# A change to a kernel

A Trainium2 kernel in raw Bass. Each change is traced through the code before it is run; then its result is given, and at the end why.

## The inputs

From the reference program:

~~~python
kernel_name = 'mk_decoder_preln_d1_seqx_r4_2eb16f'
~~~

The reference program's inputs, by name, type and shape:

~~~text
x: float32 [4, 512, 1024]
ctx_1024: float32 [4, 64, 256]
mask_SxS2_ff0: float32 [512, 64]
L0_attn_Wq: float32 [1024, 1024]
L0_attn_bq: float32 [1024]
L0_attn_Wk: float32 [512, 1024]
L0_attn_bk: float32 [512]
L0_attn_Wv: float32 [512, 1024]
L0_attn_bv: float32 [512]
L0_ffn_gate_q: int32 [3584, 1024]
L0_ffn_gate_absmax: float32 [57344]
L0_ffn_up_q: int32 [3584, 1024]
L0_ffn_up_absmax: float32 [57344]
L0_ffn_down_q: int32 [1024, 3584]
L0_ffn_down_absmax: float32 [57344]
~~~

## The kernel

This version passes the check below. Parts that the changes do not touch are left out, as marked.

~~~python
import math
import numpy as np
import concourse.bass as bass
from concourse import mybir
from collections import namedtuple
from contextlib import ExitStack
FP32 = mybir.dt.float32
FP16 = mybir.dt.float16
BF16 = mybir.dt.bfloat16
INT32 = mybir.dt.int32
ALU = mybir.AluOpType
ACT = mybir.ActivationFunctionType
AX_X = mybir.AxisListType.X
B, T, C = 4, 512, 1024
H, KV, D = 32, 16, 32
TC, KVX = 64, 8
M = 3584
P = 128
CT = C // P
QT = T // P
RT = B * QT
UNITS = KV // 4
PAIRS = 4
CHUNKS = 5
MC = M // P
GROUPS = MC // 2
HALF = 512
# ... lines 28 to 44 left out
    view = words if dt == FP32 else words.bitcast(dt)
    names = "abcde"[:len(shape) - 1]
    return view.rearrange(f"p ({' '.join(names)}) -> p {' '.join(names)}", **dict(zip(names, shape[1:])))
class Memory:
# ... lines 49 to 55 stand in the diff
            self.taken += words
            return shaped(arena[:, self.taken - words:self.taken], shape, dt)
        self.x2T = carve([P, 2, CT, P], FP16)
        self.s32 = carve([P, 2, HALF], FP32)
        self.o32 = carve([P, 2, QT, 2, D], FP32)
        self.k_raw = carve([P, KVX, TC], FP32)
        self.k_cut = carve([P, 2, KVX, TC], FP16)
        self.p_h = carve([P, 2, CHUNKS, HALF], FP16)
        self.kx_h = carve([P, KVX, 4 * TC], FP16)
        self.kx_l = carve([P, KVX, 4 * TC], FP16)
        self.ox32 = carve([P, 2, 8, D], FP32)
        self.v_raw = carve([P, KVX, D], FP32)
# ... lines 68 to 82 stand in the diff
        self.ident_b = sb("ident_b", [P, P], BF16)
        self.mask_qk = sb("mask_qk", [P, P], BF16)
        self.mask_kq = sb("mask_kq", [P, P], BF16)
        small = sb("small", [P, 3 * UNITS + 3], FP32)
        self.bias_qk = small[:, 0:3 * UNITS].rearrange("p (u k) -> p u k", k=3)
        self.minus_half, self.above, self.below = [small[:, 3 * UNITS + n:3 * UNITS + n + 1] for n in range(3)]
        self.vx_l = sb("vx_l", [P, KVX, 2 * (D + 1)], FP16)
        self.x_unit = sb("x_unit", [P, 2, QT, 2, P], FP32)
        self.x_row = sb("x_row", [P, 2, C], FP32)
        self.xT = sb("xT", [P, QT, 2, CT, P], FP16)
        self.x1T = sb("x1T", [P, 2, CT, P], FP16)
        self.xn = sb("xn", [P, 2, C], FP32)
# ... lines 95 to 100 stand in the diff
        self.bank = [self.ps[:, i, :] for i in range(8)]
        units = [self.x_unit[:, n, :, :, :].rearrange("p q a r -> p (q a r)") for n in range(2)]
        self.last_row = [self.x_row[:, 0, :]] + units + [self.x_row[:, 1, :]]
        self.feed_homes(arena)
    def feed_homes(self, arena):
        def flat(buf, dims):
            return buf[:].rearrange(f"p {dims} -> p ({dims})")
        def pieces(buf, size):
            return [buf[:, at:at + size] for at in range(0, buf.shape[1], size)]
# ... lines 110 to 114 left out
        p_h, p_l = [[buf[:, b, 1:CHUNKS, :].rearrange("p k n -> p (k n)").bitcast(FP32) for b in range(2)]
                    for buf in (self.p_h, self.p_l)]
        unit = [self.x_unit[:, n, :, :, :].rearrange("p q a r -> p (q a r)") for n in range(2)]
        block = 2 * KT * HALF
# ... lines 119 to 122 left out
        self.fx1 = arena[:, 0:4 * strip].bitcast(FP16).rearrange("p (j m a c n) -> p j m a c n", j=4, m=7, a=2, c=KT)
        self.copies = x1T.bitcast(FP32).rearrange("p (n t) -> p n t", n=2)
        self.sums = [[self.proj32[:, n, :] for n in range(2)] + pieces(nat, HALF),
                     pieces(k_rows.bitcast(FP32), HALF) + [q_rows[:, 14 * HALF:16 * HALF].bitcast(FP32)]]
        units = pieces(q_rows, 2 * HALF) + pieces(k_rows, 2 * HALF) + pieces(x1T, 2 * HALF)
        self.fw = [[at.rearrange("p (a n) -> p a n", a=2) for at in units[7 * n:7 * n + 7]] for n in range(2)]
        self.codes = flat(self.proj32, "a t").bitcast(INT32).rearrange("p (a t) -> p a t", a=2)
        self.scales = nat[:, 0:2 * HALF].rearrange("p (a t) -> p a t", a=2)
        held = pieces(w_l[:, 3 * block:4 * block].bitcast(FP32), HALF) + [nat[:, 2 * HALF:3 * HALF]]
        self.line_first, self.line = held + [p_l[1][:, 0:HALF]], held + [self.p32[:, 2, :]]
        self.quarter_first = pieces(p_h[0], HALF) + pieces(p_h[1], HALF)
        self.quarter = pieces(xT[:, block:2 * block].bitcast(FP32), HALF)
        self.w_sum_first, self.w_sum = pieces(p_l[0], HALF), [self.p32[:, n, :] for n in range(2)]
        self.c32 = self.x_row[:, 0, :].rearrange("p (n t) -> p n t", n=2)
        self.h32 = pieces(xT[:, 0:block].bitcast(FP32), HALF) + pieces(unit[0], HALF) + pieces(unit[1], HALF)
        self.h_box = flat(self.xn, "n c")[:, 0:3 * HALF].bitcast(FP16).rearrange("p (s q a n) -> p s q a n", s=3, q=4, a=2)
        self.quarter_early = flat(self.xn, "n c")[:, 3 * HALF:4 * HALF]
        self.down = [self.x_row[:, 1, :].bitcast(FP16)] + pieces(q_rows[:, 0:4 * C], 2 * C) + pieces(w_h, 2 * C) \
# ... lines 141 to 144 left out
        self.y = [arena[:, C * r:C * r + C] for r in range(14)] + [xT[:, 0:block].bitcast(FP32)[:, C * r:C * r + C]
                                                                    for r in range(2)]
class Feed:
# ... lines 148 to 160 left out
    SUM_OF = {M2: (0, 1, ALU.add), M1: (2, 1, ALU.add), M6: (0, 2, ALU.subtract), M5: (2, 3, ALU.add),
              M7: (3, 1, ALU.subtract)}
# ... lines 163 to 168 left out
    def __init__(self, nc, ctx, t, dram):
        def sb(name, shape, dt):
            return ctx.enter_context(nc.sbuf_tensor(name, shape, dt))
        def sem(name):
# ... lines 173 to 179 stand in the diff
        self.pair_stat = sem("pair_stat")
        self.pair_root = sem("pair_root")
        self.pair_xn = sem("pair_xn")
        self.pair_turned = sem("pair_turned")
# ... lines 184 to 219 left out
        for which in range(1 if j >= self.SET else 2):
            src = self.dram["x2"][2 * (j // 4) + which, P * (j % 4):P * (j % 4) + P, :]
            sp.dma_start(self.row(j, which), src).then_inc(self.pair_loaded[j % 2], 16)
    def stat(self, dve, j, last_ready=None):
        dve.wait_ge(self.pair_loaded[j % 2], 32 * (j // 2 + 1) if j < self.SET else 64 + 16 * ((j - self.SET) // 2 + 1))
        for which in range(2):
# ... lines 226 to 228 left out
            for half in range(2):
                self.nc.vector.bn_stats(self.stats[:, which, half, :], row[:, HALF * half:HALF * half + HALF])\
# ... lines 231 to 241 left out
    def normal(self, dve, j):
# ... lines 243 to 245 left out
        for which in range(2):
            row = self.row(j, which)
            self.nc.vector.tensor_scalar(row, row, self.mean_var[:, j % 2, which, 0:1],
                                         self.rstd[:, j % 2, which:which + 1], ALU.subtract, ALU.mult)\
                .then_inc(self.pair_xn, 1)
    def turn(self, pe, j, phase):
# ... lines 252 to 258 left out
        for dst, (which, half) in zip(self.turned_banks(j), (((0, 0), (1, 1)), ((1, 0), (0, 1)))[phase]):
            for c in range(self.KT):
                at = P * (self.KT * half + c)
                mm = self.nc.tensor.transpose(self.t.bank[dst][:, P * c:P * c + P], self.row(j, which)[:, at:at + P],
                                              self.t.ident[:, :])
            mm.then_inc(self.pair_turned, 1)
# ... lines 265 to 302 left out
        at = [self.down_tile(d) for d in range(len(self.EARLY))]
        return at.index(t) if t in at else None
# ... lines 305 to 371 left out
    def subtract(self, dve, t):
# ... lines 373 to 413 left out
    def cut_low(self, pool, k, m):
        pool.wait_ge(self.w_high, 7 * k + self.CUT_AT[m] + 1)
        self.nc.gpsimd.tensor_tensor(self.t.fw[k % 2][m][:, 1, :], self.w_source(k, m), self.t.fw[k % 2][m][:, 0, :],
                                     ALU.subtract).then_inc(self.w_low, 1)
Rest = namedtuple("Rest", "banks_free arena_free scores_done scores_turned row_done")
def attention(nc, ctx, block, t, feed, dram):
    def sb(name, shape, dt):
        return ctx.enter_context(nc.sbuf_tensor(name, shape, dt))
# ... lines 422 to 438 left out
    p32 = t.p32
    p_h = t.p_h
    p_l = t.p_l
# ... lines 442 to 457 left out
    bank = t.bank
    S_BANK, PROJ_BANK, T_BANK, O_BANK, XO_BANK = 0, 2, 4, 6, 7
    MAX_COL = 264
    S_OF, T_OF = (0, 0, 1, 0, 1), (0, 1, 0, 1, 1)
    XS_OF, XT_OF = 1, 0
    zeroed = sem("zeroed")
    selected = sem("selected")
# ... lines 465 to 497 left out
    v_low = sem("v_low")
# ... lines 499 to 502 left out
    max_out = sem("max_out")
    max_stacked = [sem(f"max_stacked{i}") for i in range(2)]
    t_scored = sem("t_scored")
    t_exp = sem("t_exp")
    p_high = sem("p_high")
    p_low = sem("p_low")
    o_done = sem("o_done")
    o_recip = sem("o_recip")
    o_read = sem("o_read")
# ... lines 512 to 525 left out
    NP = UNITS * PAIRS
    NS = B * NP
    NU = B * UNITS
    NX = QT * 4
# ... lines 530 to 538 stand in the diff
        return kind_in(s - 1) if k == 0 else None
    def v_cut_in(s):
        for u in ((s + 2) // 4, (s + 3) // 4):
            if 0 <= u < NU and s == PAIRS * u - 2:
# ... lines 543 to 566 left out
    def turn_bank(s):
        return T_BANK + 1 if s == TO - 1 else PROJ_BANK + 1 - s % 2
# ... lines 569 to 580 left out
    LS_BANK, LT_BANK, LO_BANK, LN_BANK = 0, 5, 4, 1
# ... lines 582 to 610 left out
    def t_place(hh, kt, qt):
        if kt == 0:
            return hh, P * qt
        if kt == 1:
            return 2 + hh, P + P * (qt - 1)
        if kt == 2:
            return 4, 256 * hh + P * (qt - 2)
        return 2 + hh, 0
    @block.sync
    def _(sp):
# ... lines 621 to 646 left out
        def store_x1(u):
            sp.wait_ge(o_added, PAIRS * (u + 1))
# ... lines 649 to 676 left out
        def stack_rows(u, kind):
            if kind == 0 and u >= 2:
                sp.wait_ge(t_scored, CHUNKS * PAIRS * (u - 1))
# ... lines 680 to 689 left out
        def stack_max(m):
            u, half = m // 2, m % 2
            sp.wait_ge(max_out, m + 1)
# ... lines 693 to 792 left out
        for s in range(0, TO):
            step(s)
            if s == NS + 1:
# ... lines 796 to 809 left out
        for j in range(2):
            rows, cols = slice(TC * j, TC * j + TC), slice((D + 1) * j, (D + 1) * j + D)
            sp.dma_start(t.vx_last[rows, :, cols], dram["ctx_v"][B - 1, :, :].rearrange("t (g d) -> t g d", d=D))\
# ... lines 813 to 836 left out
    def _(pool):
# ... lines 838 to 841 left out
        def low_part(f):
            n, k = f // CHUNKS, f % CHUNKS
            pool.wait_ge(p_high, f + 1)
            nc.gpsimd.tensor_tensor(p_l[:, n % 2, k, :], p32[:, f % 3, :], p_h[:, n % 2, k, :],
                                    ALU.subtract).then_inc(p_low, 1)
        def add_pair(n):
            u, j = n // PAIRS, n % PAIRS
            if j == 0:
                pool.wait_ge(x_loaded[u % 2], 16 * QT * (u // 2 + 1))
            pool.wait_ge(o_read, n + 1)
            x = x_unit[:, u % 2, :, :, D * j:D * j + D]
            nc.gpsimd.tensor_tensor(x, o32[:, n % 2, :, :, :], x, ALU.add).then_inc(o_added, 1)
        def shift(x, s):
            pool.wait_ge(x_topped, x + 1)
            s = s.rearrange("p (a t) -> p a t", t=TC)
            nc.gpsimd.tensor_tensor(s, s, s_top[:, x % 4, :].unsqueeze(2).broadcast_to([P, 8, TC]), ALU.subtract)\
# ... lines 858 to 860 left out
            pool.wait_ge(x_read, x + 1)
            cols = row[:, 8 * D * (n % 4):8 * D * (n % 4 + 1)]
            nc.gpsimd.tensor_tensor(cols, ox32[:, x % 2, :, :].rearrange("p a d -> p (a d)"), cols, ALU.add)\
                .then_inc(x_added, 1)
# ... lines 865 to 885 stand in the diff
                add_cross(y, x_row[:, x1_slot(y % NX // 4), :])
            pair_lows(s, 1)
        def pair_lows(s, at):
            for j, lows in ((pair_in(s - 2), ((5, 6), ())), (pair_in(s - 1), ((2, 3), (4,))), (pair_in(s), ((), (0, 1)))):
# ... lines 890 to 892 left out
        def first_weights(n):
            if n in (3, 5, 7, 9):
                if n == 3:
                    pool.wait_ge(o_done, NS)
# ... lines 897 to 908 left out
        pool.wait_ge(zeroed, 4)
        nc.gpsimd.affine_select(out=t.ident[:, :], in_=t.ident[:, :], compare_op=ALU.not_equal, fill=1.0, base=0,
                                pattern=[[-1, P]], channel_multiplier=1).then_inc(selected, 1)
# ... lines 912 to 918 stand in the diff
        nc.gpsimd.affine_select(out=t.ident_b[:, :], in_=t.ident_b[:, :], compare_op=ALU.not_equal, fill=1.0,
                                base=0, pattern=[[-1, P]], channel_multiplier=1).then_inc(selected, 1)
        nc.gpsimd.affine_select(out=t.mask_qk[:, :], in_=t.mask_qk[:, :], compare_op=ALU.is_ge, fill=NEG, base=0,
# ... lines 922 to 935 stand in the diff
        ln_root(LN_AT["cross", B - 1, 1])
        pool.wait_ge(v_out, NU)
        pool.wait_ge(o_done, NS)
        nc.gpsimd.memset(t.vx_last, 0.0).then_inc(last_cleared, 1)
        for j in range(2):
            pool.wait_ge(last_cleared, 1 + j)
            nc.gpsimd.memset(t.vx_last[TC * j:TC * j + TC, :, (D + 1) * j + D:(D + 1) * j + D + 1], 1.0)\
                .then_inc(last_cleared, 1)
        pool.wait_ge(last_cleared, 3)
        for n in range(NX + 3):
            x = LATE_X + n
            if n < NX:
                shift(x, p32[:, x % 3, :])
# ... lines 949 to 962 left out
    def _(pe):
        turned_in = {PROJ_BANK: 0, PROJ_BANK + 1: 0, LN_BANK: 0, T_BANK + 1: 0}
# ... lines 965 to 972 left out
        def ln_turn(at, half, dst, free=()):
# ... lines 974 to 981 left out
            for c in range(4):
                mm = nc.tensor.transpose(bank[dst][:, P * c:P * c + P],
                                         xn[:, xn_slot(*what), P * (4 * half + c):P * (4 * half + c + 1)],
                                         t.ident[:, :])
            mm.then_inc(ln_turned, 1)
# ... lines 987 to 990 left out
        def project(q, piece):
            u, kind = q // 4, q % 4
            b, g = u // UNITS, u % UNITS
            dst = bank[PROJ_BANK + q % 2]
            cols = slice(HALF * g + P * kind, HALF * g + P * kind + P)
            if piece == 0:
# ... lines 997 to 999 left out
                elif q % NP == 0:
# ... lines 1001 to 1004 left out
            if q % NP == 0 and b > 0:
# ... lines 1006 to 1009 left out
                for c in range(CT // 2 * (piece % 2), CT // 2 * (piece % 2 + 1)):
                    for m, (w, half) in enumerate(((t.w_h, 0), (t.w_h, 1), (t.w_l, 0))):
                        mm = nc.tensor.matmul(dst[:, rows], w[:, c, cols], xT[:, first:first + 2, half, c, :],
                                              start=(c == 0 and m == 0), stop=(c == CT - 1 and m == 2))
            elif kind < 3:
                for c in (2 * piece, 2 * piece + 1):
                    if b == 0 and kind == 0:
                        pe.wait_ge(w_low, 4 * g + piece + 1)
                    for m, (w, half) in enumerate(((t.w_h, 0), (t.w_h, 1), (t.w_l, 0))):
                        mm = nc.tensor.matmul(dst[:, :], w[:, c, cols], xT[:, :, half, c, :],
                                              start=(c == 0 and m == 0), stop=(c == CT - 1 and m == 2))
            else:
                rows = slice(P * piece, P * piece + P)
                for c in range(CT):
                    for m, (w, half) in enumerate(((t.w_h, 0), (t.w_h, 1), (t.w_l, 0))):
                        mm = nc.tensor.matmul(dst[:, rows], xT[:, piece, half, c, :], w[:, c, cols],
                                              start=(c == 0 and m == 0), stop=(c == CT - 1 and m == 2))
                if q % NP == NP - 1 and piece < 3:
                    mm.then_inc(x_used, 1)
            if piece == 3:
                mm.then_inc(proj_done, 1)
        def score(n, k):
            u, j = n // PAIRS, n % PAIRS
# ... lines 1033 to 1039 left out
            else:
                free = (CHUNKS * (n - 1) + 4, CHUNKS * n + 1, CHUNKS * n, CHUNKS * n + 2, CHUNKS * n + 3)[k]
                if free > 0:
                    pe.wait_ge(maxed, free)
            dst = bank[S_BANK + S_OF[k]]
            for col, hh, qt, keys in score_parts(k):
                nc.tensor.matmul(dst[:, col:col + keys], t.q_rows[0:96, u % 2, 2 * j + hh, P * qt:P * qt + P],
                                 t.k_rows[0:96, u % 2, j, 0:keys], start=True, stop=False)
                mm = nc.tensor.matmul(dst[:, col + P * qt:col + P * qt + P], t.ident_b[:, :], t.mask_qk[:, :],
                                      start=False, stop=True)
            mm.then_inc(scored, 1)
        def turn_max(m):
            half = m % 2
            pe.wait_ge(rows_maxed, 4 * (m + 1))
            if m >= 1:
                pe.wait_ge(max_out, m)
                pe.wait_ge(o_read, 2 * m - 1)
            nc.tensor.transpose(bank[O_BANK][0:PAIRS * QT, MAX_COL:MAX_COL + P],
                                row_max[:, 2 * half:2 * half + 2, :, :].rearrange("p j a q -> p (j a q)"),
                                t.ident[:, :]).then_inc(max_turned, 1)
        def t_score(n, k):
            u, j = n // PAIRS, n % PAIRS
# ... lines 1062 to 1066 left out
            else:
                free = (CHUNKS * (n - 1) + 3, CHUNKS * n, CHUNKS * n + 1, CHUNKS * n + 2, CHUNKS * n + 4)[k]
                if free > 0:
                    pe.wait_ge(t_exp, free)
            dst = bank[T_BANK + T_OF[k]]
            for col, hh, kt in t_parts(k):
                nc.tensor.matmul(dst[:, col:col + T - P * kt], t.k_rows[0:97, u % 2, j, P * kt:P * kt + P],
                                 t.q_rows[0:97, u % 2, 2 * j + hh, P * kt:T], start=True, stop=False)
# ... lines 1075 to 1080 stand in the diff
                pe.wait_ge(v_low, u + 1)
            pe.wait_ge(p_low, CHUNKS * (n + 1))
            pe.wait_ge(max_out, min(n // 2 + (n % 2), NS // 2 - 1) + 1)
            if n >= 1:
                pe.wait_ge(o_read, n)
            for qt in range(QT):
                for hh in range(2):
                    col = (D + 1) * (2 * qt + hh)
                    for kt in range(qt + 1):
# ... lines 1090 to 1096 stand in the diff
                        nc.tensor.matmul(out[:, col:col + D], high, v[:, D + 1:2 * D + 1],
                                         start=False, stop=False)
                        mm = nc.tensor.matmul(out[:, col:col + D + 1], low, v[:, 0:D + 1],
                                              start=False, stop=(kt == qt))
            mm.then_inc(o_done, 1)
        def x_score(x, dst, turned):
# ... lines 1103 to 1105 left out
            for part in range(2):
                g = 2 * (n % 4) + part
                for i, (half, k) in enumerate(((0, t.kx_h), (1, t.kx_h), (0, t.kx_l))):
                    mm = nc.tensor.matmul(bank[dst][:, 256 * part:256 * part + 256],
                                          turned[:, half, g, :], k[:, g, :], start=(i == 0), stop=(i == 2))
            mm.then_inc(x_scored, 1)
        def x_turn(x, dst, e):
            pe.wait_ge(x_exp, x + 1)
            for i in range(4):
                mm = nc.tensor.transpose(bank[dst][:, P * i:P * i + P], e[:, P * i:P * i + P], t.ident[:, :])
            mm.then_inc(x_turned, 1)
        def x_weigh(x, dst, high, low):
# ... lines 1118 to 1121 left out
            W = 2 * (D + 1)
            for i in range(4):
                g = 2 * (n % 4) + i // 2
                for m, (p, v) in enumerate(((high, t.vx_h), (high, t.vx_l), (low, t.vx_h))):
                    mm = nc.tensor.matmul(bank[dst][:, W * i:W * i + W], p[:, P * i:P * i + P],
                                          v[:, g, :], start=(m == 0), stop=(m == 2))
            mm.then_inc(x_done, 1)
        def last_weigh(x):
# ... lines 1130 to 1134 left out
            W = 2 * (D + 1)
            for i in range(4):
                g = 2 * (n % 4) + i // 2
                mm = nc.tensor.matmul(bank[LO_BANK][:, W * i:W * i + W], t.px_last[:, x % 2, P * i:P * i + P],
                                      t.vx_last[:, g, :], start=True, stop=True)
            mm.then_inc(x_done, 1)
        def step(s):
# ... lines 1142 to 1145 left out
            for k in range(CHUNKS):
                if 0 <= s + 2 < NS:
                    score(s + 2, k)
                f = 5 * s + k - 3
                if 0 <= f < CHUNKS * NS:
                    t_score(f // CHUNKS, f % CHUNKS)
                if k == 0 and x is not None:
                    if x % 4 == 0:
                        pe.wait_ge(ln_low, 2 * LN_AT["cross", x // NX, x % NX // 4] + 2)
                    if s + 1 < NS:
                        pe.wait_ge(maxed, CHUNKS * (s + 2))
# ... lines 1157 to 1159 left out
                if k == 1:
                    if s % 2 == 0 and 0 <= s < NS:
                        turn_max(s // 2)
                    if y is not None:
                        pe.wait_ge(t_exp, min(CHUNKS * (s - 1) + 3, CHUNKS * NS))
                        if y >= 1:
                            pe.wait_ge(x_low, y)
                        x_turn(y, T_BANK + XT_OF, s32[:, y % 2, :])
                if turn_in(s) and k in (1, 3):
                    at = LN_AT[turn_in(s)]
                    free = (t_exp, CHUNKS * NS) if s == TO - 1 else kind_read(min(s - 1 - FROM, NP * B - 1 - (s + 1) % 2))
                    ln_turn(at, k // 2, turn_bank(s), (free,))
                if pair_in(s) is not None and k in (1, 3):
                    pair_turn(pair_in(s), k // 2)
                if k == 3 and y is not None:
                    if y >= 1:
# ... lines 1176 to 1182 stand in the diff
            pe.wait_ge(x_low, LATE_X - 1)
            x_turn(LATE_X - 1, T_BANK + XT_OF, s32[:, (LATE_X - 1) % 2, :])
            for n in range(NX + 2):
                x = LATE_X + n
                if n < NX:
# ... lines 1188 to 1190 left out
                    if n == 0:
                        pe.wait_ge(maxed, CHUNKS * NS)
# ... lines 1193 to 1198 left out
                if 1 <= n <= NX:
                    if n >= 2:
                        pe.wait_ge(x_high, x - 1)
                    x_turn(x - 1, LT_BANK, p32[:, (x - 1) % 3, :])
# ... lines 1203 to 1205 left out
                for at, half in late_halves(n):
                    ln_turn(LN_AT[at], half, LN_BANK, ((x_masked, LATE_X), (maxed, CHUNKS * NS)))
                if n in (11, 12, 15, 16):
                    feed.turn(pe, 4 + n // 15, (n + 1) % 2 if n >= 15 else n - 11)
        pe.wait_ge(selected, 1)
        for i in range(4):
            for half in range(2):
# ... lines 1213 to 1219 stand in the diff
    def _(act):
        def cut_w(n):
            act.wait_ge(w_loaded[n % 4], 16 * (n // 4 + 1))
            g, c = n // 4, 2 * (n % 4)
            nc.scalar.activation(t.w_h[:, c:c + 2, HALF * g:HALF * g + HALF], w_raw[n % 4], ACT.Copy,
                                 scale=W_SCALE).then_inc(w_high, 1)
        def ln_high_part(at, half, src, dst):
            act.wait_ge(ln_turned, 2 * at + half + 1)
            nc.scalar.activation(dst[:, 0, 4 * half:4 * half + 4, :],
                                 bank[src][:, :].rearrange("p (c n) -> p c n", n=P), ACT.Copy)\
# ... lines 1230 to 1233 left out
        def turn_high(s, half):
# ... lines 1235 to 1239 left out
            elif half == 0 and what == "cross" and b == B - 1:
                act.wait_ge(proj_done, NP * B)
            elif half == 0 and what == "cross" and NX * b + 4 * i > 0:
                act.wait_ge(x_scored, NX * b + 4 * i)
            ln_high_part(LN_AT[what, b, i], half, turn_bank(s), turned_into(what, b, i))
        def proj_part(q):
            u, kind = q // 4, q % 4
            act.wait_ge(proj_done, q + 1)
            if q >= 2:
                if kind == 1:
                    if u >= 1:
                        act.wait_ge(v_low, u)
# ... lines 1252 to 1254 left out
            nc.scalar.activation(proj32[:, q % 2, :], bank[PROJ_BANK + q % 2][:, :], ACT.Identity,
# ... lines 1256 to 1260 left out
            if u >= 1:
                act.wait_ge(nat_stored[kind], 16 * u)
            nc.scalar.activation(nat[:, kind, 0, :], proj32[:, q % 2, :], ACT.Copy).then_inc(proj_high, 1)
        def v_part(u):
# ... lines 1265 to 1271 stand in the diff
            half = m % 2
            act.wait_ge(max_turned, m + 1)
            if m >= 2:
                act.wait_ge(max_stacked[half], 16 * (m // 2))
            nc.scalar.activation(neg_max[:, half, :], bank[O_BANK][0:PAIRS * QT, MAX_COL:MAX_COL + P],
# ... lines 1277 to 1285 stand in the diff
            act.wait_ge(t_exp, f + 1)
            if k == 0 and n >= 2:
                act.wait_ge(o_done, n - 1)
            nc.scalar.activation(p_h[:, n % 2, k, :], p32[:, f % 3, :], ACT.Copy).then_inc(p_high, 1)
        def x_exps(x, e):
            act.wait_ge(x_shifted, x + 1)
            nc.scalar.activation(e, e, ACT.Exp).then_inc(x_exp, 1)
        def x_high_part(x, src, high):
            act.wait_ge(x_turned, x + 1)
            nc.scalar.activation(high, bank[src][:, :], ACT.Copy).then_inc(x_high, 1)
        def step(s):
            x, y = cross_in(s), crossed(s - 1 - X_LAG, s)
            late = None
            for k in range(CHUNKS):
                f = 5 * s + k - 3
                if 0 <= f < CHUNKS * NS:
                    exps(f)
                if k == 1 and s % 2 == 0 and 0 <= s < NS:
# ... lines 1304 to 1312 stand in the diff
                late = kind_out(s, k)
                if late is not None and late % 4 == 3:
                    late = None
                if late is not None:
# ... lines 1317 to 1324 left out
                if k == 1 and y is not None:
                    if y >= 1:
                        act.wait_ge(x_done, y)
                    x_high_part(y, T_BANK + XT_OF, px_h)
# ... lines 1329 to 1341 left out
        def first_weights(n):
            if 0 <= n < 8:
                if n == 0:
                    act.wait_ge(feed.pair_turned, 16)
                    act.wait_ge(o_done, NS)
                    act.wait_ge(o_read, NS)
                    act.wait_ge(x_read, LATE_X)
                feed.draw(act, n // 2, n % 2)
            for m in {6: (M2,), 7: (M4,), 8: (M1, M3), 9: (M6,), 10: (M5,), 11: (M7,)}.get(n, ()):
                if n == 6:
                    act.wait_ge(t_scored, CHUNKS * NS)
# ... lines 1353 to 1355 left out
        cut_w(0)
        row_high(QT - 1)
        for n in range(1, 4):
            cut_w(n)
# ... lines 1360 to 1366 stand in the diff
                    cut_w(4 + 2 * (s - FROM) + n)
        act.wait_ge(x_done, LATE_X - 1)
        x_high_part(LATE_X - 1, T_BANK + XT_OF, px_h)
        for n in range(5, 7):
            feed.x_cut_high(act, feed.SET - 1, n)
        for n in range(NX + 2):
            x = LATE_X + n
            if 1 <= n <= NX:
                if n == 1:
                    act.wait_ge(o_done, NS)
                if n >= 3:
                    act.wait_ge(x_done, x - 2)
                x_high_part(x - 1, LT_BANK, t.px_last[:, (x - 1) % 2, :])
            if n < NX:
                x_exps(x, p32[:, x % 3, :])
# ... lines 1382 to 1386 left out
            if n == 12:
                act.wait_ge(x_done, LATE_X)
                act.wait_ge(o_added, NS)
# ... lines 1390 to 1394 left out
    def _(dve):
        def cut_w(n):
            g, c = n // 4, 2 * (n % 4)
            cols = (slice(None), slice(c, c + 2), slice(HALF * g, HALF * g + HALF))
            dve.wait_ge(w_high, n + 1)
            nc.vector.scalar_tensor_tensor(t.w_l[cols], w_raw[n % 4], W_SCALE, t.w_h[cols],
                                           ALU.mult, ALU.subtract).then_inc(w_low, 1)
        def cut_context(c, part):
# ... lines 1403 to 1414 left out
            if part == 2:
                dve.wait_ge(ctx_high, 2 * c + 2)
                nc.vector.tensor_tensor(k_cut[:, 1, :, :], k_raw[:, :, :], k_cut[:, 0, :, :], ALU.subtract)\
                    .then_inc(ctx_low, 1)
            if part == 3:
                nc.vector.tensor_tensor(v_cut[:, 1, :, :], v_raw[:, :, :], v_cut[:, 0, :, :], ALU.subtract)\
                    .then_inc(ctx_low, 1)
        def ln_stats(at, row):
            s = at % 4
            for half in range(2):
                nc.vector.bn_stats(stats[:, at % 2, half, :], row[:, HALF * half:HALF * half + HALF])\
# ... lines 1426 to 1431 left out
        def ln_normal(at, row):
# ... lines 1433 to 1438 left out
            nc.vector.tensor_scalar(xn[:, slot, :], row, mean_var[:, s, 0:1], rstd[:, s:s + 1],
                                    ALU.subtract, ALU.mult).then_inc(ln_xn, 1)
        def ln_low_part(at, half, src, dst):
            dve.wait_ge(ln_high, 2 * at + half + 1)
            cols = slice(4 * half, 4 * half + 4)
            nc.vector.tensor_tensor(dst[:, 1, cols, :], bank[src][:, :].rearrange("p (c n) -> p c n", n=P),
                                    dst[:, 0, cols, :], ALU.subtract).then_inc(ln_low, 1)
# ... lines 1446 to 1453 left out
        def turn_stats(at):
# ... lines 1455 to 1457 left out
            elif b == B - 1:
# ... lines 1459 to 1462 left out
        def nat_low(q):
            u, kind = q // 4, q % 4
            dve.wait_ge(proj_high, 3 * u + kind + 1)
            nc.vector.tensor_tensor(nat[:, kind, 1, :], proj32[:, q % 2, :], nat[:, kind, 0, :],
                                    ALU.subtract).then_inc(proj_low, 1)
        def v_biased(u):
# ... lines 1469 to 1471 left out
            bias = t.bias_v[:, P * g:P * g + P].unsqueeze(1).broadcast_to([P, QT, P])
            nc.vector.scalar_tensor_tensor(proj32[:, 1, :].rearrange("p (q n) -> p q n", n=P),
                                           bank[PROJ_BANK + 1][:, :].rearrange("p (q n) -> p q n", n=P),
# ... lines 1475 to 1483 stand in the diff
                                 bank[S_BANK + S_OF[k]][:, :].rearrange("p (a n) -> p a n", n=P), AX_X)\
                .then_inc(maxed, 1)
        def row_maxima(m):
            half = m % 2
            dve.wait_ge(maxed, CHUNKS * 2 * (m + 1))
# ... lines 1489 to 1497 left out
        def pair_out(n):
            dve.wait_ge(o_done, n + 1)
            out = bank[O_BANK][:, 0:(D + 1) * 2 * QT].rearrange("p (s d) -> p s d", d=D + 1)
# ... lines 1501 to 1504 left out
            nc.vector.tensor_tensor(o32[:, n % 2, :, :, :].rearrange("p q a d -> p (q a) d"), out[:, :, 0:D],
                                    r_sum[:, n % 2, :].unsqueeze(2).broadcast_to([P, 2 * QT, D]), ALU.mult)\
                .then_inc(o_read, 1)
        def x_soft(x, src, s):
            s = s.rearrange("p (a t) -> p a t", t=TC)
            dve.wait_ge(x_scored, x + 1)
            nc.vector.tensor_tensor(s, bank[src][:, :].rearrange("p (a t) -> p a t", t=TC),
# ... lines 1512 to 1515 left out
        def x_low_part(x, src, high, low):
            dve.wait_ge(x_high, x + 1)
            nc.vector.tensor_tensor(low, bank[src][:, :], high, ALU.subtract).then_inc(x_low, 1)
        def x_out(x, src):
            dve.wait_ge(x_done, x + 1)
            out = bank[src][:, 0:(D + 1) * 8].rearrange("p (s d) -> p s d", d=D + 1)
# ... lines 1522 to 1528 left out
        def step(s):
# ... lines 1530 to 1532 left out
            for k in range(CHUNKS):
                if 0 <= s + 2 < NS:
                    maximum(s + 2, k)
                if k == 0:
                    if 2 <= s <= NS + 1:
# ... lines 1538 to 1548 left out
                if k == 2:
                    if v_cut_in(s) is not None:
                        v_low_part(v_cut_in(s))
                    if y is not None:
                        x_low_part(y, T_BANK + XT_OF, px_h, px_l)
# ... lines 1554 to 1565 left out
                if j is not None and k in (2, 4):
                    if j == 0 and k == 2:
                        dve.wait_ge(v_low, NU)
# ... lines 1569 to 1574 left out
            if s % 2 == 1 and 0 <= s + 1 < NS:
# ... lines 1576 to 1601 left out
        for s in range(FROM, TO):
            step(s)
            if s < 0:
# ... lines 1605 to 1611 stand in the diff
                x_low_part(LATE_X - 1, T_BANK + XT_OF, px_h, px_l)
            for at, half in late_halves(n - 1):
                ln_low_part(LN_AT[at], half, LN_BANK, xT[:, at[2], :, :, :])
            if 0 <= n < NX:
                if n >= 3:
                    dve.wait_ge(x_turned, x - 2)
                x_soft(x, LS_BANK, p32[:, x % 3, :])
# ... lines 1619 to 1637 left out
            if 1 <= n <= 8:
                at = (n - 1) // 2
                if n == 2:
                    dve.wait_ge(o_done, NS)
                feed.greater(dve, at, range(4) if n % 2 else range(4, 6))
                if n % 2 == 0:
                    feed.subtract(dve, at)
# ... lines 1645 to 1659 left out
def feed_forward(nc, ctx, block, t, feed, rest, dram):
# ... lines 1661 to 1758 left out
        for at in range(6, 8):
# ... lines 1760 to 1789 left out
    def _(pool):
        def down_low(at):
# ... lines 1792 to 1795 left out
            nc.gpsimd.tensor_tensor(d[:, 1, cols], feed.quarter(at), d[:, 0, cols], ALU.subtract).then_inc(d_low, 1)
        def hidden_low(n):
            box = h_box[:, n % BOXES, :, :, :]
            pool.wait_ge(h_high, n + 1)
            nc.gpsimd.tensor_tensor(box[:, :, 1, :], h_at(n)[2].rearrange("p (q t) -> p q t", t=P), box[:, :, 0, :],
                                    ALU.subtract).then_inc(h_low, 1)
# ... lines 1802 to 1861 left out
        for n, at in enumerate(LATE):
# ... lines 1863 to 1867 left out
    def _(pe):
        def multiply(s, m):
# ... lines 1870 to 1884 left out
            for n in range(3 * KT):
                c = n // 3
                w, x = ((0, 0), (0, 1), (1, 0))[n % 3]
                mm = nc.tensor.matmul(out, t.fw[k % 2][m][:, w, P * c:P * c + P], feed.x_of(nb, m, x, c),
                                      start=(n == 0 and m in (M1, M2, M3, M6)),
                                      stop=(n == 3 * KT - 1), skip_group_check=m in (M4, M5, M7))
            mm.then_inc(product, 1)
# ... lines 1892 to 1901 left out
        def down(idx):
# ... lines 1903 to 1911 left out
            for n, chunk in enumerate(range(SLAB_AT[s], SLAB_AT[s + 1])):
# ... lines 1913 to 1915 left out
                for m, (h, w) in enumerate(((0, 0), (0, 1), (1, 0))):
                    for half in range(2):
                        mm = nc.tensor.matmul(ps[:, 2 * (idx % 3) + half, :], hT[:, n, h, :],
                                              d[:, w, HALF * half:HALF * half + HALF],
                                              start=(n == 0 and m == 0), stop=(n == SLABS[s] - 1 and m == 2))
            mm.then_inc(down_done, 1)
# ... lines 1922 to 2044 left out
        for before, at in zip(LATE, LATE[1:]):
# ... lines 2046 to 2050 left out
    def _(dve):
        def differ(s):
            dve.wait_ge(product, 7 * s + POS[M3] + 1)
            dve.wait_ge(copied, 2 * s + 1)
            nc.vector.tensor_tensor(c32(s, 1), ps_bank(s, 2), c32(s, 1), ALU.subtract).then_inc(differed, 1)
# ... lines 2056 to 2158 left out
def kernel(x, ctx_1024, mask_SxS2_ff0, L0_attn_Wq, L0_attn_bq, L0_attn_Wk, L0_attn_bk, L0_attn_Wv, L0_attn_bv,
# ... lines 2160 to 2196 left out
    dram["xT"] = nc.dram_tensor("xT_parts", [2, QT, P, 2 * C], FP16, kind="Internal").ap()
# ... lines 2198 to 2203 left out
~~~

## The check

Each version is built for the chip and then run in the instruction-level simulator with its race detector on. The run must end, and the outputs must be finite and agree with the reference within bounds. A version can fail by a data race, a semaphore race, a deadlock, NaN or inf, wrong values, a read of memory that it has not written, or a refusal by the build. The simulator fills memory that was never written with NaN and refuses most reads of bytes that still belong to an earlier tile.

## Change 1, to the kernel above

~~~diff
--- before.py
+++ after.py
@@ -49,7 +49,7 @@
     def __init__(self, nc, ctx):
         def sb(name, shape, dt):
             return ctx.enter_context(nc.sbuf_tensor(name, shape, dt))
-        arena = sb("arena", [P, 14360], FP32)
+        arena = sb("arena", [P, 14376], FP32)
         self.taken = 0
         def carve(shape, dt):
             words = math.prod(shape[1:]) * (4 if dt == FP32 else 2) // 4
@@ -68,15 +68,18 @@
         self.v_cut = carve([P, 2, KVX, D], FP16)
         self.px_h = carve([P, HALF], FP16)
         self.px_l = carve([P, HALF], FP16)
-        self.v_parts = carve([P, 2, QT, PAIRS, 2 * D + 1], FP16)
+        values = carve([P, 2, QT * PAIRS * (D + 1)], FP32)
+        self.v32 = values.rearrange("p b (q j n) -> p b q j n", q=QT, j=PAIRS)
+        self.v_parts = [values[:, b, 0:QT * PAIRS * (2 * D + 1) // 2].bitcast(FP16)
+                        .rearrange("p (q j n) -> p q j n", q=QT, j=PAIRS) for b in range(2)]
         self.mask = carve([P, QT, TC], FP32)
         self.vx_h = carve([P, KVX, 2 * (D + 1)], FP16)
         self.p_l = carve([P, 2, CHUNKS, HALF], FP16)
         self.bias_v = carve([P, KV * D], FP32)
-        self.vx_last = arena[:, 13336:13336 + KVX * 2 * (D + 1)].rearrange("p (g n) -> p g n", g=KVX)
-        self.px_last = self.v_parts[:].rearrange("p b q j n -> p (b q j n)")[:, 0:4 * HALF].bitcast(FP32) \
-            .rearrange("p (b n) -> p b n", b=2)
+        self.vx_last = arena[:, 13352:13352 + KVX * 2 * (D + 1)].rearrange("p (g n) -> p g n", g=KVX)
+        self.px_last = values.rearrange("p b n -> p (b n)")[:, 0:2 * HALF].rearrange("p (b n) -> p b n", b=2)
         self.f_stats = arena[:, 14336:14360].rearrange("p (w h n) -> p w h n", w=2, h=2)
+        self.f_moments = arena[:, 14360:14376].rearrange("p (b w n) -> p b w n", b=2, w=2)
         self.w_h = sb("w_h", [P, CT, 4 * HALF], FP16)
         self.w_l = sb("w_l", [P, CT, 4 * HALF], FP16)
         self.ident = sb("ident", [P, P], FP32)
@@ -95,6 +98,8 @@
         self.proj32 = sb("proj32", [P, 2, T], FP32)
         self.nat = sb("nat", [P, 3, 2, T], FP16)
         self.p32 = sb("p32", [P, 3, HALF], FP32)
+        self.p_wide = [buf[:].rearrange("p b k n -> p (b k n)").bitcast(FP32)[:, HALF * k:HALF * k + HALF]
+                       for buf in (self.p_h, self.p_l) for k in range(CHUNKS)]
         self.q_rows = sb("q_rows", [P, 2, 2 * PAIRS, T], FP16)
         self.k_rows = sb("k_rows", [P, 2, PAIRS, T], FP16)
         self.ps = ctx.enter_context(nc.psum_tensor("ps", [P, 8, HALF], FP32))
@@ -173,7 +178,7 @@
             return ctx.enter_context(nc.semaphore(name))
         self.nc, self.t, self.dram = nc, t, dram
         self.stats = t.f_stats
-        moments = sb("f_moments", [P, 2, 2, 4], FP32)
+        moments = t.f_moments
         self.mean_var, self.var_eps, self.rstd = moments[:, :, :, 0:2], moments[:, :, :, 2], moments[:, :, :, 3]
         self.pair_loaded = [sem(f"pair_loaded{i}") for i in range(2)]
         self.last_stored = [sem(f"last_stored{i}") for i in range(QT)]
@@ -530,9 +535,14 @@
     NW = UNITS * CT // 2
     FROM = -6
     X_LAG = NP + 4
+    WIDE = NS - 2 * PAIRS
+    RING = 3 + 2 * CHUNKS
     M1, M2, M3, M4, M5, M6, M7 = range(7)
     TO = NS + 4
     LATE_X = NX * (B - 1)
+    def wide_p(f):
+        n = (f - CHUNKS * WIDE) % RING
+        return p32[:, (CHUNKS * WIDE + n) % 3, :] if n < 3 else t.p_wide[n - 3]
     def kind_in(s):
         return s - FROM if 0 <= s - FROM < NP * B else None
     def kind_out(s, k):
@@ -865,21 +875,21 @@
         def step(s):
             x = cross_in(s)
             for f in (5 * s - 4, 5 * s - 3):
-                if 0 <= f < CHUNKS * NS:
+                if 0 <= f < CHUNKS * WIDE:
                     low_part(f)
                 if f == 5 * s - 4 and 2 <= s <= NS + 1:
                     add_pair(s - 2)
             if x is not None:
                 shift(x, s32[:, x % 2, :])
             for f in (5 * s - 2, 5 * s - 1):
-                if 0 <= f < CHUNKS * NS:
+                if 0 <= f < CHUNKS * WIDE:
                     low_part(f)
             if turn_in(s + 1):
                 ln_root(LN_AT[turn_in(s + 1)])
             if pair_in(s + 1) is not None:
                 feed.root(pool, pair_in(s + 1))
             pair_lows(s, 0)
-            if 0 <= 5 * s < CHUNKS * NS:
+            if 0 <= 5 * s < CHUNKS * WIDE:
                 low_part(5 * s)
             y = crossed(s - 1 - X_LAG, s)
             if y is not None:
@@ -912,7 +922,7 @@
         for i in range(4):
             ln_root(i)
         pool.wait_ge(ln_xn, 4)
-        cleared = [t.ident_b, t.mask_qk, t.mask_kq, t.v_parts, t.kx_h, t.kx_l, t.vx_h, t.vx_l]
+        cleared = [t.ident_b, t.mask_qk, t.mask_kq, t.v32, t.kx_h, t.kx_l, t.vx_h, t.vx_l]
         for buf in cleared:
             nc.gpsimd.memset(buf[:], 0.0).then_inc(zeroed, 1)
         pool.wait_ge(zeroed, len(cleared) + 4)
@@ -922,14 +932,15 @@
                                 pattern=[[-1, P]], channel_multiplier=1).then_inc(selected, 1)
         nc.gpsimd.affine_select(out=t.mask_kq[:, :], in_=t.mask_kq[:, :], compare_op=ALU.is_ge, fill=NEG, base=0,
                                 pattern=[[1, P]], channel_multiplier=-1).then_inc(selected, 1)
-        nc.gpsimd.memset(t.v_parts[:, :, :, :, D:D + 1], 1.0).then_inc(selected, 1)
-        pool.wait_ge(selected, 5)
+        for b in range(2):
+            nc.gpsimd.memset(t.v_parts[b][:, :, :, D:D + 1], 1.0).then_inc(selected, 1)
+        pool.wait_ge(selected, 6)
         nc.gpsimd.memset(t.k_rows[96:97, :, :, :], 1.0).then_inc(selected, 1)
         for j in range(2):
-            pool.wait_ge(selected, 6 + j)
+            pool.wait_ge(selected, 7 + j)
             nc.gpsimd.memset(t.vx_h[TC * j:TC * j + TC, :, (D + 1) * j + D:(D + 1) * j + D + 1], 1.0)\
                 .then_inc(selected, 1)
-        pool.wait_ge(selected, 8)
+        pool.wait_ge(selected, 9)
         for s in range(0, TO):
             step(s)
         pair_lows(TO, 0)
@@ -1075,6 +1086,21 @@
                 mm = nc.tensor.matmul(dst[:, col:col + P], t.ident_b[:, :], t.mask_kq[:, :],
                                       start=False, stop=True)
             mm.then_inc(t_scored, 1)
+        def weigh_wide(n):
+            u, j = n // PAIRS, n % PAIRS
+            if j == 0:
+                pe.wait_ge(v_low, u + 1)
+            pe.wait_ge(t_exp, CHUNKS * (n + 1))
+            pe.wait_ge(max_out, min(n // 2 + (n % 2), NS // 2 - 1) + 1)
+            pe.wait_ge(o_read, n)
+            for qt in range(QT):
+                for hh in range(2):
+                    col = (D + 1) * (2 * qt + hh)
+                    for kt in range(qt + 1):
+                        k, at = t_place(hh, kt, qt)
+                        mm = nc.tensor.matmul(bank[O_BANK][:, col:col + D + 1], wide_p(CHUNKS * n + k)[:, at:at + P],
+                                              t.v32[:, u % 2, kt, j, :], start=(kt == 0), stop=(kt == qt))
+            mm.then_inc(o_done, 1)
         def weigh(n):
             u, j = n // PAIRS, n % PAIRS
             if j == 0:
@@ -1090,7 +1116,7 @@
                         k, at = t_place(hh, kt, qt)
                         high = p_h[:, n % 2, k, at:at + P]
                         low = p_l[:, n % 2, k, at:at + P]
-                        v = t.v_parts[:, u % 2, kt, j, :]
+                        v = t.v_parts[u % 2][:, kt, j, :]
                         out = bank[O_BANK]
                         nc.tensor.matmul(out[:, col:col + D + 1], high, v[:, 0:D + 1],
                                          start=(kt == 0), stop=False)
@@ -1176,7 +1202,7 @@
                         pe.wait_ge(x_read, y)
                     x_weigh(y, XO_BANK, px_h, px_l)
                 if k == 4 and 1 <= s <= NS:
-                    weigh(s - 1)
+                    (weigh if s - 1 < WIDE else weigh_wide)(s - 1)
                 if kind_in(s) is not None and k < 4 and s != -2:
                     project(kind_in(s), k)
         def last_cross():
@@ -1213,7 +1239,7 @@
                 ln_turn(i, half, PROJ_BANK + half)
         for s in range(FROM, TO):
             if s == -2:
-                pe.wait_ge(selected, 8)
+                pe.wait_ge(selected, 9)
             step(s)
         last_cross()
     @block.scalar
@@ -1265,7 +1291,8 @@
             act.wait_ge(v_out, u + 1)
             if u >= 2:
                 act.wait_ge(o_done, PAIRS * (u - 1))
-            nc.scalar.activation(t.v_parts[:, u % 2, :, :, 0:D],
+            values = t.v_parts[u % 2] if PAIRS * u < WIDE else t.v32[:, u % 2, :, :, :]
+            nc.scalar.activation(values[:, :, :, 0:D],
                                  proj32[:, 1, :].rearrange("p (q j d) -> p q j d", q=QT, d=D), ACT.Copy)\
                 .then_inc(v_high, 1)
         def max_rows(m):
@@ -1277,9 +1304,14 @@
                                  ACT.Copy, scale=-1.0).then_inc(max_out, 1)
         def exps(f):
             act.wait_ge(t_scored, f + 1)
-            if f >= 3:
+            n = f - CHUNKS * WIDE
+            if 3 <= f and n < 3:
                 act.wait_ge(p_low, f - 2)
-            nc.scalar.activation(p32[:, f % 3, :], bank[T_BANK + T_OF[f % CHUNKS]][:, :], ACT.Exp,
+            elif n in (3, 3 + CHUNKS):
+                act.wait_ge(o_done, WIDE)
+            elif n >= RING:
+                act.wait_ge(o_done, WIDE + (n - RING) // CHUNKS + 1)
+            nc.scalar.activation(p32[:, f % 3, :] if n < 0 else wide_p(f), bank[T_BANK + T_OF[f % CHUNKS]][:, :], ACT.Exp,
                                  scale=SELF_SCALE).then_inc(t_exp, 1)
         def high_part(f):
             n, k = f // CHUNKS, f % CHUNKS
@@ -1304,9 +1336,9 @@
                     max_rows(s // 2)
                 if k == 1 and v_cut_in(s) is not None:
                     v_part(v_cut_in(s))
-                if k != 3 and 0 <= f - 1 < CHUNKS * NS:
+                if k != 3 and 0 <= f - 1 < CHUNKS * WIDE:
                     high_part(f - 1)
-                if k == 2 and 0 <= f < CHUNKS * NS:
+                if k == 2 and 0 <= f < CHUNKS * WIDE:
                     high_part(f)
                 if late is not None:
                     nat_part(late)
@@ -1360,7 +1392,7 @@
         act.wait_ge(small_loaded, 48)
         for s in range(FROM, TO):
             if s == -2:
-                act.wait_ge(selected, 8)
+                act.wait_ge(selected, 9)
             step(s)
             if s < 0:
                 for n in range(2):
@@ -1475,9 +1507,12 @@
                                            1.0 / W_SCALE, bias, ALU.mult, ALU.add).then_inc(v_out, 1)
         def v_low_part(u):
             dve.wait_ge(v_high, u + 1)
-            nc.vector.tensor_tensor(t.v_parts[:, u % 2, :, :, D + 1:2 * D + 1],
+            if PAIRS * u >= WIDE:
+                nc.vector.memset(t.v32[:, u % 2, :, :, D:D + 1], 1.0).then_inc(v_low, 1)
+                return
+            nc.vector.tensor_tensor(t.v_parts[u % 2][:, :, :, D + 1:2 * D + 1],
                                     proj32[:, 1, :].rearrange("p (q j d) -> p q j d", q=QT, d=D),
-                                    t.v_parts[:, u % 2, :, :, 0:D], ALU.subtract).then_inc(v_low, 1)
+                                    t.v_parts[u % 2][:, :, :, 0:D], ALU.subtract).then_inc(v_low, 1)
         def maximum(n, k):
             dve.wait_ge(scored, CHUNKS * n + k + 1)
             nc.vector.reduce_max(block_max[:, n % PAIRS, k, :],
@@ -1605,7 +1640,7 @@
                 for n in range(2):
                     cut_w(4 + 2 * (s - FROM) + n)
             if s == -1:
-                dve.wait_ge(selected, 8)
+                dve.wait_ge(selected, 9)
         for n in range(-2, NX + 4):
             x = LATE_X + n
             if n == -2:
~~~

### Trace

1. Hunks in order.
 - Arena 14360 to 14376 words. `v_parts` becomes `values` [P,2,528] FP32 with two views, `v32` and the list `v_parts[b]`.
 - `vx_last` moves 13336 to 13352; `px_last` is re-based on `values`; `f_moments` is at 14360:14376.
 - `p_wide`: ten FP32 [P,512] views over `p_h` and `p_l`.
 - Feed moments use `t.f_moments`.
 - `WIDE`, `RING`, `wide_p`.
 - Pool `low_part` is limited to f < CHUNKS*WIDE.
 - Clearing uses `v32`; two ones-memsets; `selected` totals 9.
 - PE gains `weigh_wide`; `weigh` indexes `v_parts[u % 2]`.
 - ACT: `v_part`, `exps`, `high_part` limits.
 - DVE: `v_low_part` memset for late units.

2. Arena sum. Carves before `values`: x2T 1024, s32 1024, o32 512, k_raw 512, k_cut 512, p_h 2560, kx_h 1024, kx_l 1024, ox32 512, v_raw 256, v_cut 256, px_h 256, px_l 256 = 9728. `values` takes 1056, to 10784; mask to 11040; vx_h to 11304; p_l to 13864; bias_v to 14376. The arena is exactly filled. It grows 64 bytes and the separate `f_moments` of 64 bytes goes, so SBUF use is level.

3. Overlays. `vx_last` occupies 13352..13880, p_l words 2048 to the end plus 16 words of bias_v; formerly 13336 against p_l at 11288, the same relative place. Its clearing follows `pool.wait_ge(v_out, NU)` and `pool.wait_ge(o_done, NS)`, which cover bias_v and every p_l reader. `px_last` is 9728..10752, within `values`, and its first writer waits `o_done, NS`.

4. Does the 16-word shift break the feed's tiling of the arena? `fx1` and `y` use 0..14336 in 512- and 1024-word pieces. The moved edges 10784, 11040, 11304, 13352, 13864 and 13880 lie in the same 512-word blocks as 10768, 11024, 11288, 13336, 13848 and 13864 did. `w_sum_first` goes to 11560..12584, formerly 11544..12568, again the same blocks. `line_first` ends at 13352, where `vx_last` begins. The set of overlapping pieces is unchanged.

5. `f_moments` now lies on bias_v words 496..511, read by `v_biased` for g=3, last at u=15. Can a moment be written first? DVE issues the 16th `v_low` in `v_low_part(15)`, behind `dve.wait_ge(v_high, u + 1)`, ahead of the first pair's statistics. The 16th `v_low` follows `v_high` 16, which follows `v_out` 16, the last bias read. The Pool's root comes after DVE statistics in the feed's chain; its own wait is in a left-out line. Statistics already lived in that tail at 14336. The bytes lie beyond `y`'s last arena word.

6. Set-up counts. ident 1, ident_b 2, mask_qk 3, mask_kq 4, ones 5 and 6, k_rows 7, vx_h 8 and 9. The waits 6, 7, 8, 9 match; PE, ACT, DVE and Pool ask for 9. `v_parts[b]` is 520 words = 1040 FP16 = 4·4·65. The zeroing of all 1056 words precedes through the `zeroed` wait.

7. Numbers: NS 64, WIDE 56, first wide f = 280, last 319 (n = 39). The last `high_part`: step 56, k=2 gives f-1 = 278 and f = 279; at k=4, f-1 = 280 is refused. Pool at s=56 does 276, 277, 278, 279 and refuses 280. So `p_low` reaches 280, which `weigh(55)` needs. Printed waits above that: none, since `exps` asks at most 280 at f=282 and larger f use `o_done`. Left-out waits on `p_low` cannot be checked.

8. p32 handover. f=280 uses (280+0)%3 = slot 1, last used by f=277; the wait is `p_low` 278. f=281 waits 279, f=282 waits 280. Each covers its old slot's Pool reader; the ACT high-part reader is covered because `low_part` waited `p_high`.

9. p_wide first use. n=3..7 are the p_h views, n=8..12 the p_l views. Each crosses b halves: view 2 holds b=0,k=4 and b=1,k=0. Could the other half still be in use? `o_done` ≥ 56 means all sixteen-bit weighs 0..55 finished, and these waited for `p_low`, so Pool's reads of p_h and writes of p_l are over too.

10. Does that wait deadlock? `exps(283)` is at s=57, k=1. PE runs `weigh(55)` at s=56, k=4, after `t_score(281)`, which needs `t_exp` 280. `weigh(55)` needs `max_out` 29, given by ACT at s=56, k=1, `o_read` 55 from DVE at s=56, and `p_low` 280 from `high_part(279)` at s=56, k=2. All precede `exps(283)` in ACT's order. No cycle.

11. Ring reuse. n=13 overwrites n=0 (pair 56) and waits `o_done` 57. n=18 over n=5 (pair 57) waits 58. n=26 over n=13 (pair 58) waits 56+2+1 = 59. n=39 over n=26 (pair 61) waits 62; that exp is at s=64, k=2, while `weigh_wide(61)` runs at s=62. `weigh_wide(63)` at s=64, k=4 asks `t_exp` 320, produced at k=2.

12. Values. u=14 (b=0): ACT waits `o_done` 52, ending unit 12, the former user of half 0. u=15 waits 56. `v32[:, b]` does not cross into the other half (528-word rows). ACT writes columns 0..31, DVE column 32 after `v_high`, and PE waits `v_low` u+1. All 33 columns are fresh. proj32's high read is done when `v_low` rises.

13. `weigh_wide` operands: FP32 [128,128] and FP32 [128,33], output 33 columns in one bank; groups run one after another with start at kt=0, as the PSUM page of the Trainium skill requires for bits cleared per bank. `max_out` and `o_read` n keep bank O apart from ACT and DVE. The ones column gives the sum, so the ratio equals the three-term FP16 product within rounding.

14. PE now reads p32 until weigh 63: n=39 is slot 1. Who overwrites it? Late `x_soft` writes slot x%3, x=49 being slot 1. DVE has already passed `pair_out(63)`'s `o_done` 64 at s=65, and it also waits `x_scored`, produced after the loop on PE. Closed. Feed users of p_h and p_l show `o_done, NS` waits on ACT and Pool, and DVE follows `pair_out(63)`.

15. Weighing: no fault in the printed lines. The riskiest access is the exp into p_h and p_l views spanning both halves; `act.wait_ge(o_done, WIDE)` closes it, and `WIDE + (n - RING) // CHUNKS + 1` closes reuse. What remains is an unseen wait on `p_low` or `p_high` above 280, which would hang. The forecast is a pass.

Verdict before the run: it passes the check (chance of passing: 86 in 100).

### Result

The version passed the check. It also gave the right result on a Trainium2 chip.

## Why change 1 passed

A near version failed with a data race:

~~~text
RaceCondition: Single-core race (core 0)
WRITE(p32) without proper synchronization with prior op READ(p32) which is Pool instruction #459, but this WRITE is only synchronized with Pool instructions through #456.
Prior Instruction I-1870 :  PL TensorTensor wait:S[p_high]>=280 out=[dt.float16@arena_set+27216:[[28752, 128], [1, 512]]] in=[dt.float32@p32_set:[[1536, 128], [1, 512]], dt.float16@arena_set+11776:[[28752, 128], [1, 512]]] op=AluOpType.subtract  update:S[p_low]++1
[cut]
~~~

From that version to this one:

~~~diff
--- before.py
+++ after.py
@@ -99,7 +99,6 @@
         self.nat = sb("nat", [P, 3, 2, T], FP16)
         self.p32 = sb("p32", [P, 3, HALF], FP32)
-        self.p_ring = [self.p32[:, n, :] for n in range(3)] \
-            + [buf[:].rearrange("p b k n -> p (b k n)").bitcast(FP32)[:, HALF * k:HALF * k + HALF]
-               for buf in (self.p_h, self.p_l) for k in range(CHUNKS)]
+        self.p_wide = [buf[:].rearrange("p b k n -> p (b k n)").bitcast(FP32)[:, HALF * k:HALF * k + HALF]
+                       for buf in (self.p_h, self.p_l) for k in range(CHUNKS)]
         self.q_rows = sb("q_rows", [P, 2, 2 * PAIRS, T], FP16)
         self.k_rows = sb("k_rows", [P, 2, PAIRS, T], FP16)
@@ -538,10 +537,11 @@
     X_LAG = NP + 4
     WIDE = NS - 2 * PAIRS
+    RING = 3 + 2 * CHUNKS
     M1, M2, M3, M4, M5, M6, M7 = range(7)
     TO = NS + 4
     LATE_X = NX * (B - 1)
     def wide_p(f):
-        n = f - CHUNKS * WIDE
-        return t.p_ring[n % len(t.p_ring)]
+        n = (f - CHUNKS * WIDE) % RING
+        return p32[:, (CHUNKS * WIDE + n) % 3, :] if n < 3 else t.p_wide[n - 3]
     def kind_in(s):
         return s - FROM if 0 <= s - FROM < NP * B else None
@@ -1310,6 +1310,6 @@
             elif n in (3, 3 + CHUNKS):
                 act.wait_ge(o_done, WIDE)
-            elif n >= len(t.p_ring):
-                act.wait_ge(o_done, WIDE + (n - len(t.p_ring)) // CHUNKS + 1)
+            elif n >= RING:
+                act.wait_ge(o_done, WIDE + (n - RING) // CHUNKS + 1)
             nc.scalar.activation(p32[:, f % 3, :] if n < 0 else wide_p(f), bank[T_BANK + T_OF[f % CHUNKS]][:, :], ACT.Exp,
                                  scale=SELF_SCALE).then_inc(t_exp, 1)
~~~

The riskiest point is the handover of `p32` from rotation by `f % 3` to the 13-place ring at f=280. `exps(280)` waits `act.wait_ge(p_low, f - 2)`, that is 278, so Pool is only known to have finished `low_part` through f=277. A safe write must therefore go to the slot f=277 used, which is 1. The new `wide_p` keeps that phase: `p32[:, (CHUNKS * WIDE + n) % 3, :] if n < 3` gives slots 1, 2, 0 for f=280, 281, 282, whose previous users are f=277, 278, 279. The waits 278, 279, 280 match them.

The near version restarted the ring at its first entry: `return t.p_ring[n % len(t.p_ring)]` put f=280 in slot 0, which f=279 used. The message's reader waits `S[p_high]>=280`, so it is `low_part(279)`. It reads `p32_set` from its start, slot 0, and writes arena+27216, which is `p_l[:, 1, 4, :]`. The writer is not named; likely it is `exps(280)`, the only early ring write to slot 0. The deciding rule comes from code and message: the wait must cover the last reader of the slot written.

Later entries are held by `act.wait_ge(o_done, WIDE)` and `WIDE + (n - RING) // CHUNKS + 1`. The version passed and was right on a chip; the near version on a chip is not run.

The trace in hindsight. Step 8 decided it: it gave f=280 slot 1, last used by f=277, under a wait of 278, the very point where the near version raced. Step 15 ranked the `p_h`/`p_l` views as riskier, though the handover is where the near version broke.

Step 9 is false in "Each crosses b halves". A half is 1280 words and a view 512, so of the five views per buffer only view 2 (words 1024 to 1535) crosses; views 0 and 1 lie in b=0, and 3 and 4 in b=1. Its conclusion stands, since `o_done` 56 covers both halves.

Steps 4, 5, 10 and 14 rested partly on left-out lines. The pass settles the doubt in steps 7 and 15 about an unseen wait above 280, which would have hung.

To carry over. When a rotating buffer is extended into a longer ring partway through a loop, recompute the slot index at the switch and check that each first write lands in the slot whose last reader the unchanged wait covers.
